# A change to a kernel

A Trainium2 kernel in raw Bass. Each change is traced through the code before it is run; then its result is given, and at the end why.

## The inputs

From the reference program:

~~~python
kernel_name = 'mk_prb_d2_jaxref_r8_3b51f5'
~~~

The reference program's inputs, by name, type and shape:

~~~text
L0_attn_x: float32 [1, 2048, 128]
L0_attn_gamma: float32 [128]
L0_attn_w_q: float32 [128, 1024]
L0_attn_w_kv: float32 [128, 2048]
L0_attn_null_kv: float32 [16, 4, 64]
L0_attn_q_scale: float32 [64]
L0_attn_k_scale: float32 [64]
L0_attn_w_out: float32 [1024, 128]
L0_ffn_ln_g: float32 [128]
L0_ffn_ln_b: float32 [128]
L0_ffn_Wr: float32 [128, 7]
L0_ffn_W1: float32 [7, 128, 512]
L0_ffn_W3: float32 [7, 128, 512]
L0_ffn_W2: float32 [7, 512, 128]
L0_ffn_W1s: float32 [128, 512]
L0_ffn_W3s: float32 [128, 512]
L0_ffn_W2s: float32 [512, 128]
L1_attn_W_q: float32 [128, 128]
L1_attn_b_q: float32 [128]
L1_attn_W_k: float32 [128, 128]
L1_attn_b_k: float32 [128]
L1_attn_W_v: float32 [128, 128]
L1_attn_b_v: float32 [128]
L1_attn_W_o: float32 [128, 128]
L1_attn_b_o: float32 [128]
L1_ffn_Wg: float32 [128, 8]
L1_ffn_W1: float32 [8, 128, 512]
L1_ffn_b1: float32 [8, 512]
L1_ffn_W2: float32 [8, 512, 128]
L1_ffn_b2: float32 [8, 128]
~~~

## The kernel

This version passes the check below. Parts that the changes do not touch are left out, as marked.

~~~python
from contextlib import ExitStack
from dataclasses import dataclass
import numpy as np
import concourse.bass as bass
from concourse import mybir
ALU = mybir.AluOpType
ACT = mybir.ActivationFunctionType
F32 = mybir.dt.float32
F16 = mybir.dt.float16
BF16 = mybir.dt.bfloat16
U32 = mybir.dt.uint32
I32 = mybir.dt.int32
AX_X = mybir.AxisListType.X
P = 128
# ... lines 15 to 17 left out
QW = 512
NQB = T // QW
TPQ = QW // P
# ... lines 21 to 43 left out
HPG1 = 4
GROUPS = H1 // HPG1
# ... lines 46 to 95 left out
def prepare(nc, mem, layer, dram, parts=None):
    routed = E - 1 if layer == 0 else E
    capacity = CAP0 if layer == 0 else CAP1
    with ExitStack() as ctx:
        def sb(name, shape, dt=F32):
            return ctx.enter_context(nc.sbuf_tensor(f"{name}_{layer}", shape, dt))
        def sem(name):
            return ctx.enter_context(nc.semaphore(f"{name}_{layer}"))
# ... lines 104 to 120 left out
        before = sb("before", [P, 2 * NT, E])
# ... lines 122 to 379 left out
        def _(pool):
# ... lines 381 to 385 left out
            if layer == 1:
                pool.memset(mem.values_all[:, :, :, :, :], 1.0).then_inc(values_set, 1)
# ... lines 388 to 393 left out
        def _(act):
# ... lines 395 to 402 left out
            act.activation(small[:, 7, :], small[:, 6, :], ACT.Exp).then_inc(exp_ready, 1)
            if layer == 1:
                act.activation(soft[:, :, :], soft[:, :, :], ACT.Exp).then_inc(exp_ready, 1)
                act.wait_ge(raw_ready, NT)
                act.wait_ge(values_set, 1)
                for a in range(HPG1):
                    v = raw[:, :, 2 * P:3 * P].rearrange("p t (g a d) -> p g t a d", a=HPG1, d=DH1)
                    act.copy(mem.values_all[:, :, :, a, 0:DH1], v[:, :, :, a, :])
                for n in range(2 * PARTS):
                    for half in range(2):
                        u = 2 * n + half
                        act.wait_ge(parts_turned, u + 1)
                        act.copy(part_t[:, n, 2 * QW * half:2 * QW * (half + 1)], ps_t[u % 3]).then_inc(parts_read, 1)
# ... lines 416 to 418 left out
        def _(pe):
# ... lines 420 to 437 left out
            if layer == 1:
# ... lines 439 to 446 left out
                for n in range(2 * PARTS):
                    pe.wait_ge(parts_ready, n + 1)
                    for half in range(2):
                        u = 2 * n + half
                        if u >= 3:
                            pe.wait_ge(parts_read, u - 2)
                        for j in range(NT // 2):
                            mm = pe.transpose(ps_t[u % 3][:, P * j:P * j + P],
                                              part[:, n // PARTS, n % PARTS, NT // 2 * half + j, :], mem.ident_h[:, :])
# ... lines 456 to 481 left out
def experts(nc, mem, layer, dram, beside=None):
    with ExitStack() as ctx:
        def sb(name, shape, dt=F32):
            return ctx.enter_context(nc.sbuf_tensor(f"f_{name}_{layer}", shape, dt))
        def sem(name):
            return ctx.enter_context(nc.semaphore(f"f_{name}_{layer}"))
        def banks(name, n):
            return [ctx.enter_context(nc.psum_tensor(f"f_{name}{k}_{layer}", [P, QW], F32)) for k in range(n)]
# ... lines 490 to 708 left out
                                    ([(result[b][0:odd, whole:whole + 1, :], ps_y[b][0:odd, P * whole:P * whole + D])] if odd else [])):
                    ins = dve.tensor_copy(here.rearrange("p c d -> p (c d)"), there)
                ins.then_inc(y_read, 1)
            def add_shared(q):
                dve.wait_ge(down_done, q + 1)
                acc = mem.acc[:, TPQ * q:TPQ * q + TPQ, :].rearrange("p t d -> p (t d)")
                dve.tensor_tensor(acc, ps_y[q % 2][:, :], acc, ALU.add).then_inc(y_read, 1)
            def step(i, blocks):
                places = places_of(i, blocks) if is_along(i) else None
                def along(count):
                    for _ in range(count if places else 0):
                        beside.vector(dve, next(places), units)
                for n in range(blocks):
                    g = i * step_blocks + n
                    for f in range(FC):
                        if f == 1 and is_block(g + 1):
                            turn_x(g + 1, (n + 1) % 2)
                        if gated:
                            gate_unit(n % 2, width, f, g * FC + (shared * FC + f + 1))
                        along(1 if f != 1 or n == 0 else 1 + TPQ)
                        if f == FC - 1 and n > 0:
                            take((n - 1) % 2, g + shared, i * (per * row_dmas) + ((n - 1) // 2 + 1) * row_dmas)
                along(TPQ)
                take((blocks - 1) % 2, g + (shared + 1), i * (per * row_dmas) + ((blocks - 1) // 2 + 1) * row_dmas)
            if beside:
                beside.clear(dve)
            dve.memset(result[0][:, 0, 0:1], 0.0).then_inc(y_read, 2)
            dve.memset(result[0][:, 0, 1:2], 0.0).then_inc(stored[0], row_dmas)
            dve.memset(result[1][:, 0, 0:1], 0.0).then_inc(stored[1], row_dmas)
            for q in range(shared):
                for f in range(FC):
                    gate_unit(q % 2, QW, f, FC * q + f + 1)
                    if f == FC - 1 and q > 0:
                        add_shared(q - 1)
            if gated:
                add_shared(NQB - 1)
            turn_x(0, 0)
            run(dve, step)
SLOTS0 = [(qb, kb) for qb in range(NQB) for kb in range(TPQ * qb + TPQ)]
NS0 = len(SLOTS0)
KT0 = NT + 1
ENDS0 = [SLOTS0.index((qb, TPQ * qb + TPQ - 1)) for qb in range(NQB)]
LATE0 = [c for c in range(NCH) if CHUNKS[c][0] >= NT - TPQ]
EARLY0 = [[c for c in range(NCH) if CHUNKS[c][0] // TPQ == qb] for qb in range(NQB - 1)]
QK_UNITS0 = NT // 2
V_UNITS0 = (KT0 + TPQ - 1) // TPQ
WINDOW = 32
WPC = QW // WINDOW
NW = NULLS + T // WINDOW
TAB_W = KT0 + NQB * NW
NPROB = 4
RING0 = 3
PAIR_LOADS0 = 4
ZEROED0 = 12
NEWTON = 3
NEWTON_STEPS = 3 + 3 * NEWTON
EARLY_AT0 = {0: (20, 23), 1: (24, 31), 2: (31, NS0 - 1)}
MAX_AT0 = [[("late", c) for c in part] for part in spread(LATE0, 0, len(LATE0) - 1, NS0)]
for qb0, (begin, end) in EARLY_AT0.items():
    for slot0, part0 in enumerate(spread(EARLY0[qb0], begin, end, NS0)):
        MAX_AT0[slot0] += [("early", c) for c in part0]
NULLS_AT0 = len(LATE0) + 4
class Ahead0:
    def __init__(self, qk):
        self.qk = {qk + u: u for u in range(QK_UNITS0)}
        self.square = {qk + 2 * g + 2: g for g in range(NQB)}
        self.sum = {qk + 2 * g + 3: g for g in range(NQB)}
        self.newton = {qk + 2 * NQB + 2 + k: (k,) for k in range(NEWTON + 1)}
        self.norm = {qk + 2 * NQB + NEWTON + 3 + g: g for g in range(NQB)}
# ... lines 778 to 784 stand in the diff
V_AT0 = {2 + u: u for u in range(V_UNITS0)}
TRANS_AT0 = {2 * g + 1: g for g in range(NQB)}
def raws0(first, last, x):
    if x >= 2 or last:
        return []
    if first and x == 0:
        return [(1, FIRST0), (2, AFTER_FIRST0)]
    return [(x + 2, NEXT0)]
NEG_AT0 = {len(LATE0) - 1: (0, NQB - 1)} | {end: (1, qb) for qb, (_, end) in EARLY_AT0.items()}
TURN_AT0 = {1: (0, 2), 17: (0, NQB - 1), 25: (1, 0), 33: (1, 1)}
DEN_AT0 = {(end + 2) % NS0: qb for qb, end in enumerate(ENDS0)}
TAKE_AT0 = {(end + 3) % NS0: qb for qb, end in enumerate(ENDS0)}
INVERT_AT0 = {(end + 4) % NS0: qb for qb, end in enumerate(ENDS0)}
SPREAD_AT0 = {(end + 5) % NS0: qb for qb, end in enumerate(ENDS0)}
SCALE_AT0 = {(end + 6) % NS0: qb for qb, end in enumerate(ENDS0)}
OUT_AT0 = {(end + 7) % NS0: qb for qb, end in enumerate(ENDS0)}
TAIL0 = 8
@dataclass
class Unit:
    kind: str
    what: tuple
    at: int
    num: int
    acts: bool
    nth: int
    free: tuple
class Ring0:
    def __init__(self, last=None):
        self.at, self.counts = 0, [0, 0]
        self.last = list(last or [None] * RING0)
    def put(self, kind, what, acts=False):
        bank = self.at % RING0
        unit = Unit(kind, what, self.at, sum(self.counts), acts, self.counts[acts], self.last[bank])
        self.last[bank] = (acts, unit.nth)
        self.at += 1
        self.counts[acts] += 1
        return unit
    def skip(self):
        self.at += 1
    def carried(self):
        assert self.at % RING0 == 0
        return [(acts, nth - self.counts[acts]) for acts, nth in self.last]
def mask_half(mem, a, h, start, stop):
    rows = slice(P // 2 * a, P // 2 * a + P // 2)
    if a != h:
        return mem.swapped[rows, 0:P], mem.swapped[rows, P + start:P + stop]
    if start < P:
        return mem.ident_b[rows, :], mem.mask_qb[rows, start:stop]
    return mem.ident_b[rows, :], mem.mask_kb[rows, start - P:stop - P]
def mask_queries(pe, mem, blocks):
    for h in range(2):
        lo, last = P // 2 * h, []
        for a in range(2):
            select, mask = mask_half(mem, a, h, lo, P)
            last.append(pe.matmul(blocks[a][:, lo:P], select, mask, start=False, stop=h == 1))
    return last
def mask_keys(pe, mem, blocks, lo, hi):
    for h in range(2):
        end = min(hi, P + P // 2) if h == 0 else hi
        for a in range(2):
            select, mask = mask_half(mem, a, h, P + lo, P + end)
            mm = pe.matmul(blocks[a][:, 0:end - lo], select, mask, start=False, stop=h == 1)
    return mm
HALF_LOADS0 = 6
def prologue0():
    ring = Ring0()
    out = [ring.put("qk", (0, u), True) for u in range(QK_UNITS0)]
    out += [ring.put("v", (0, u), True) for u in range(V_UNITS0)]
    out += [ring.put("trans", (0, k, g)) for g in range(NQB) for k in range(2)]
    out += [ring.put("nulls", (0, a)) for a in range(2)]
    for qb in range(NQB - 1):
# ... lines 856 to 932 left out
def attention0(nc, mem, dram):
    with ExitStack() as ctx:
        def sb(name, shape, dt=F32):
            return ctx.enter_context(nc.sbuf_tensor(f"a0_{name}", shape, dt))
        def sem(name):
            return ctx.enter_context(nc.semaphore(f"a0_{name}"))
# ... lines 939 to 944 left out
        newton = sb("newton", [P, 2, NT * 4])
# ... lines 946 to 953 left out
        prob = sb("prob", [P, NPROB, 2, QW])
# ... lines 955 to 968 left out
        ps_st = [ctx.enter_context(nc.psum_tensor(f"a0_st{k}", [P, 2, QW], F32)) for k in range(2)]
        ps_ot = ctx.enter_context(nc.psum_tensor("a0_ot", [P, QW], F32))
# ... lines 971 to 996 left out
        newton_step = sem("newton_step")
# ... lines 998 to 1087 left out
        def _(pe):
# ... lines 1089 to 1092 left out
            def put(unit, base, pair, i):
# ... lines 1094 to 1140 left out
                elif kind == "den":
                    x, qb = what
                    end = ENDS0[qb]
                    pe.wait_ge(added, i * (2 * NS0) + NS0 * x + end + 1 - (NS0 if qb == NQB - 1 else 0))
                    pe.wait_ge(exp_done, i * (2 * NS0) + NS0 * x + end + 1 - (NS0 if qb == NQB - 1 else 0))
                    buf, c0 = end % NPROB, first_col0(0, TPQ - 1)
                    for a in range(2):
                        pe.matmul(bank[64 * a:64 * a + 64, :], ones[:, :], prob_sum[:, qb % 2, a, :], start=True, stop=False)
                    for a in range(2):
                        pe.matmul(bank[64 * a:64 * a + 64, QW - NULLS:QW], ones[:, :], prob[:, buf, a, 0:NULLS],
                                  start=False, stop=False)
                    for a in range(2):
                        mm = pe.matmul(bank[64 * a:64 * a + 64, c0:QW], ones[:, :], prob[:, buf, a, c0:QW],
# ... lines 1154 to 1164 left out
            def scores(x, s):
                qb, kb = SLOTS0[s]
                st = ps_st[s % 2]
                r = kb - TPQ * qb
                c0 = first_col0(qb, kb)
# ... lines 1170 to 1182 left out
                mm = products(kb, c0, slice(QW * qb + c0, QW * qb + QW), r >= 0)
                if r >= 0:
                    skip = NULLS if r == 0 else 0
                    mm = masked(c0, skip, P - skip)
# ... lines 1187 to 1190 left out
            def weighted(x, s):
                qb, kb = SLOTS0[s]
                c0 = first_col0(qb, kb)
                end = kb == TPQ * qb + TPQ - 1
                if end:
                    for a in range(2):
                        pe.matmul(ps_ot[64 * a:64 * a + 64, QW - NULLS:QW], values[x][:, kb + 1, a, :],
                                  prob[:, s % NPROB, a, 0:NULLS], start=False, stop=False)
                for a in range(2):
                    mm = pe.matmul(ps_ot[64 * a:64 * a + 64, c0:QW], values[x][:, kb, a, :], prob[:, s % NPROB, a, c0:QW],
# ... lines 1201 to 1237 left out
        def _(act):
            def take_out(qb, slots, count):
# ... lines 1240 to 1242 left out
                act.activation(out_raw[qb % 2][:, :], ps_ot[:, :], ACT.Copy).then_inc(ot_read, 1)
# ... lines 1244 to 1270 left out
            def step(i, first=False, last=False):
                base = base0(i)
                for n, x, s, one, two in slots0(first, last)[0]:
# ... lines 1274 to 1277 left out
                    if x < 2:
                        qb, kb = SLOTS0[s]
                        c0, r = first_col0(qb, kb), kb - TPQ * qb
                        act.wait_ge(st_full, slots + 1)
                        if n >= NPROB or not first:
                            act.wait_ge(pv_done, slots - NPROB + 1)
                            act.wait_ge(added, slots - NPROB + 1)
                        for a in range(2):
                            at = r + TPQ * (NQB - 1)
                            e = act.activation(prob[:, s % NPROB, a, c0:QW], ps_st[s % 2][:, a, c0:QW], ACT.Exp,
                                               bias=table[x][:, a, at:at + 1])
                            if r == TPQ - 1:
                                e = act.activation(prob[:, s % NPROB, a, 0:NULLS], ps_st[s % 2][:, a, 0:NULLS], ACT.Exp,
                                                   bias=table[x][:, a, at + 1:at + 2])
                        e.then_inc(exp_done, 1)
                    for unit in one + two:
                        if unit.kind == "den":
                            take(unit, base, i * (2 * NQB) + outs_before(*unit.what))
                        elif unit.acts or unit.kind == "trans":
                            take(unit, base)
                    for pair, at in raws0(first, last, x):
                        if s in at.square:
                            g = at.square[s]
                            taken = place0("qk", (pair, 2 * g + 1), first, last).nth + 1
                            squares(2 * i + pair, g, base[2] + taken)
            act.wait_ge(zeroed, ZEROED0)
            for unit in prologue0()[0]:
                if unit.acts or unit.kind == "trans":
                    take(unit, (0, 0, 0))
                    if unit.kind == "qk" and unit.what[1] % 2 == 1:
                        squares(0, unit.what[1] // 2, unit.nth + 1)
            step(0, first=True)
            with act.Fori(1, PAIRS // 2 - 1) as i:
                step(i)
            step(PAIRS // 2 - 1, last=True)
        @block.gpsimd
        def _(pool):
            def add(i, n, x, s, first, last):
                qb, kb = SLOTS0[s]
                r, c0 = kb - TPQ * qb, first_col0(qb, kb)
                slots = i * (2 * NS0) + n
                into = prob_sum[:, qb % 2, :, :]
                here = prob[:, s % NPROB, :, :]
                if kb == 0 or r == TPQ - 1:
                    return
                pool.wait_ge(exp_done, slots + 1)
                if kb == 1:
                    if qb >= 2 or x == 1 or not first:
                        pool.wait_ge(pv_done, slots - s + ENDS0[(qb + 2) % NQB] + 1 - (NS0 if qb < 2 else 0))
                    before = prob[:, (s - 1) % NPROB, :, :]
                    if c0 > 0:
                        pool.tensor_tensor(into[:, :, 0:c0], before[:, :, 0:c0],
                                           ones[:, 0:1].unsqueeze(1).to_broadcast([P, 2, c0]), ALU.mult)
                    pool.tensor_tensor(into[:, :, c0:QW], before[:, :, c0:QW], here[:, :, c0:QW],
                                       ALU.add).then_inc(added, 2)
                else:
                    pool.wait_ge(added, slots)
                    pool.tensor_tensor(into[:, :, c0:QW], into[:, :, c0:QW], here[:, :, c0:QW],
                                       ALU.add).then_inc(added, 2 if r == TPQ - 2 else 1)
            def normalise(pair, g):
                rows = raw[:, TPQ * g:TPQ * g + TPQ, :].rearrange("p t (g d) -> p t g d", d=DH0)
                r = rnorm[:, 4 * TPQ * g:4 * TPQ * (g + 1)].rearrange("p (t g) -> p t g", g=4)
                pool.wait_ge(newton_step, pair * NEWTON_STEPS + NEWTON_STEPS)
                pool.tensor_tensor(rows, rows, r.unsqueeze(3).to_broadcast([P, TPQ, 4, DH0]), ALU.mult).then_inc(qn_done, 1)
            def scale_out(qb, count):
                pool.wait_ge(rden_loaded, 32 * count + 32)
                pool.wait_ge(ot_read, count + 1)
                pool.tensor_tensor(out_t[:, :], out_raw[qb % 2][:, :], rden[:, :], ALU.mult).then_inc(scaled, 1)
# ... lines 1346 to 1351 stand in the diff
                        scale_out(SCALE_AT0[s], i * (2 * NQB) + outs_before(x, SCALE_AT0[s]))
                    ahead = 2 if s == ENDS0[3] else 1
                    if x < 2 and x + ahead < (2 if last else 4) and not (first and x + ahead < 3):
                        for g in POOL_NORM0.get(s, ()):
                            normalise(2 * i + x + ahead, g)
            link = chain(pool, zeroed)
            link(pool.memset(ones[:, :], 1.0))
            link(pool.memset(k_shift[:, :], 0.0))
            for a in range(2):
                link(pool.memset(k_shift[64 * a:64 * a + 1, :], 1.0))
            for x in range(2):
                link(pool.memset(q_shift[x][:, :], 0.0))
                link(pool.memset(k_hi[x][:, KW:P * KT0], 0.0))
                link(pool.memset(k_lo[x][:, KW:P * KT0], 0.0))
                link(pool.memset(values[x][:, NT, :, :], 0.0))
            for c in range(CHOICES):
                pool.indirect_dma_start(back[c // NT][:, c % NT, :], None, mem.expert_out[0][:, :],
                                        bass.IndirectOffsetOnAxis(ap=mem.slot_from[0][:, c:c + 1], axis=0)).then_inc(gathered, 16)
            pool.wait_ge(gathered, 16 * CHOICES)
            for k in range(2):
                weights = mem.weights[0][:, NT * k:NT * k + NT].unsqueeze(2).to_broadcast([P, NT, D])
                pool.tensor_tensor(back[k][:, :, :], back[k][:, :, :], weights, ALU.mult).then_inc(combined, 1)
            for k in range(2):
                pool.wait_ge(combined, k + 2)
                pool.tensor_tensor(mem.acc[:, :, :], mem.acc[:, :, :], back[k][:, :, :], ALU.add).then_inc(combined, 1)
            step(0, first=True)
            with pool.Fori(1, PAIRS // 2 - 1) as i:
                step(i)
            step(PAIRS // 2 - 1, last=True)
        @block.vector
        def _(dve):
            def take(unit, base, pair, i):
                kind, what, bank = unit.kind, unit.what, bank_of(unit)
                dve.wait_ge(ring_full, base[0] + unit.num + 1)
                if kind == "nulls":
                    a = what[1]
                    dve.tensor_copy(maxima[:, :, a, :, 0:NULLS],
                                    bank[:, 0:NULLS * NT].rearrange("p (q j n) -> p q j n", q=NQB, j=TPQ)).then_inc(done_v, 1)
                elif kind == "max":
                    x, a, c = what
                    qt, n, lo, hi = CHUNKS[c]
                    at, count = NULLS + WPC * n, (hi - lo) // WINDOW
                    dve.reduce_max(maxima[:, qt // TPQ, a, qt % TPQ, at:at + count],
                                   bank[:, 0:hi - lo].rearrange("p (w k) -> p w k", k=WINDOW), AX_X).then_inc(done_v, 1)
                elif kind == "trans":
                    x, k, g = what
                    (hi, lo), at = (((q_hi, q_lo), 0), ((k_hi, k_lo), NULLS))[k]
                    cols = slice(at + QW * g, at + QW * g + QW)
                    dve.wait_ge(hi_done, pair * (2 * NQB) + 2 * g + k + 1)
                    dve.scalar_tensor_tensor(out=lo[x % 2][:, cols], in0=bank[:, :], scalar=mem.scales[:, k:k + 1],
                                             in1=hi[x % 2][:, cols], op0=ALU.mult, op1=ALU.subtract).then_inc(done_v, 1)
                elif kind == "turn":
                    qb = what[1]
                    if not (isinstance(pair, int) and pair == 0 and qb < 2):
                        dve.wait_ge(row_loaded[(qb + 2) % NQB], 32 * pair + (32 if qb >= 2 else 0))
                    dve.tensor_copy(max_row[qb % 2][:, :], bank[:, :].bitcast(F16)[0:2 * TPQ, 0:P]).then_inc(done_v, 1)
                elif kind == "out":
                    qb = what[1]
                    acc = mem.acc[:, TPQ * qb:TPQ * qb + TPQ, :].rearrange("p t d -> p (t d)")
                    dve.tensor_tensor(acc, bank[:, :], acc, ALU.add).then_inc(done_v, 1)
            def negate(x, qb, pair, done):
                dve.wait_ge(done_v, done)
                count = NULLS + WPC * (qb + 1)
                at = KT0 + NW * qb
                lift = table[x][:, :, at:at + count].unsqueeze(2).to_broadcast([P, 2, TPQ, count])
                dve.tensor_tensor(level[:, :, :, 0:count], maxima[:, qb, :, :, 0:count], lift, ALU.add).then_inc(neg_step, 1)
                dve.wait_ge(neg_step, pair * NQB + qb + 1)
                dve.reduce_max(neg_max[:, :], level[:, :, :, 0:count].rearrange("p a j n -> p (a j) n"), AX_X,
# ... lines 1420 to 1424 left out
            def inverse_roots(pair, part):
                done = 3 * part
                def link(ins):
                    nonlocal done
                    done += 1
                    ins.then_inc(newton_step, 1)
                    dve.wait_ge(newton_step, pair * NEWTON_STEPS + done)
                half, square = newton[:, 0, :], newton[:, 1, :]
                if part == 0:
# ... lines 1434 to 1438 left out
                    dve.tensor_scalar(half, ssq[:, :], -0.5, None, ALU.mult)
                    link(dve.tensor_scalar(rnorm[:, :].bitcast(I32), square.bitcast(I32), -1.0, float(0x5F3759DF), ALU.mult, ALU.add))
                else:
                    link(dve.tensor_tensor(square, rnorm[:, :], rnorm[:, :], ALU.mult))
                    link(dve.tensor_tensor(square, square, half, ALU.mult))
# ... lines 1444 to 1454 left out
            def step(i, first=False, last=False):
                base = base0(i)
                for n, x, s, one, two in slots0(first, last)[0]:
# ... lines 1458 to 1474 left out
                    for pair, at in raws0(first, last, x):
                        if s in at.sum:
                            sums(2 * i + pair, at.sum[s])
                        for part in at.newton.get(s, ()):
                            inverse_roots(2 * i + pair, part)
                        if at is not NEXT0 and s in at.norm:
# ... lines 1481 to 1502 left out
SLOTS1 = [(qb, kt) for qb in range(NQB) for kt in range(TPQ * qb + TPQ)]
NS1 = len(SLOTS1)
ENDS1 = [SLOTS1.index((qb, TPQ * qb + TPQ - 1)) for qb in range(NQB)]
LAST_QB = NQB - 1
ALL1 = GROUPS * NS1
# ... lines 1508 to 1512 left out
TURN_AT1 = {(s1 + 1) % NS1: (ahead1 if s1 + 1 < NS1 else ahead1 - 1, qb1) for s1, (ahead1, qb1) in NEG_AT1.items()}
# ... lines 1514 to 1521 left out
GROUP_LOADS = HPG1 * HEAD_LOADS1
# ... lines 1523 to 1531 left out
def slots1():
    at, out = TURNS_BEFORE1, []
    for n in range(ALL1 + TAIL1):
        g, s = divmod(n, NS1)
# ... lines 1536 to 1540 left out
        at += HPG1 if chunk else 0
# ... lines 1542 to 1546 left out
        for qb, end in enumerate(ENDS1):
            whose, j = divmod(n - end - OUT_AFTER1, NS1)
# ... lines 1549 to 1551 left out
            for kind, after in (("trans", TRANS_AFTER1), ("proj", PROJ_AFTER1)):
                if n - end - after == NS1 * (GROUPS - 1):
# ... lines 1554 to 1561 left out
def attention1(nc, mem, dram, out, parts):
    with ExitStack() as outer:
        values_all = mem.values_all
        own = first_memory1(outer, nc)
        experts(nc, mem, 1, dram, FirstMaxima(own, dram, parts))
        attend1(nc, mem, dram, out, parts, values_all, own)
def first_memory1(ctx, nc):
# ... lines 1569 to 1573 left out
    own.fold = ctx.enter_context(nc.sbuf_tensor("a1_fold", [P, HPG1 * FOLD1], F32))
    own.maxima = ctx.enter_context(nc.sbuf_tensor("a1_maxima", [P, NQB, HPG1, TPQ, NQB], F32))
# ... lines 1576 to 1586 left out
def load_operands1(sp, own, parts, x, g):
    for a in range(HPG1):
        features = slice(DH1 * (HPG1 * g + a), DH1 * (HPG1 * g + a) + DH1)
# ... lines 1590 to 1592 left out
        sp.dma_start(own.qs[x][at:at + 2 * DH1, :],
                     parts[0, 0:1, features, :].to_broadcast([2, DH1, T])).then_inc(own.loaded[x], 16)
        sp.dma_start(own.ks[x][at:at + 2 * DH1, :], parts[1, 0:2, features, :]).then_inc(own.loaded[x], 16)
        at += 2 * DH1
        sp.dma_start(own.qs[x][at:at + DH1, :], parts[0, 1, features, :]).then_inc(own.loaded[x], 16)
        sp.dma_start(own.ks[x][at:at + DH1, :], parts[1, 0, features, :]).then_inc(own.loaded[x], 16)
def rows_of(a):
    return slice(32 * a, 32 * a + ROWS1)
def quarter(mem, a, h, lo, hi):
    table, rows = mem.turned_tables[(h - a) % HPG1], slice(32 * a, 32 * a + 32)
    return table[rows, 0:P], table[rows, lo:hi]
def max_heads1(pe, mem, own, x, c, heads, banks, full, done, free):
    qt, _, lo, hi = CHUNKS[c]
    diag = hi == P * (qt + 1)
    for a, bank, before in zip(heads, banks, free):
        if before is not None:
            pe.wait_ge(done, before)
        mm = pe.matmul(bank[:, 0:hi - lo], own.qs[x][rows_of(a), P * qt:P * qt + P], own.ks[x][rows_of(a), lo:hi],
                       start=True, stop=not diag)
        if not diag:
            mm.then_inc(full, 1)
    if diag:
        for h in range(4):
            for a, bank in zip(heads, banks):
                select, mask = quarter(mem, a, h, P + 32 * h, 2 * P)
                mm = pe.matmul(bank[:, hi - lo - P + 32 * h:hi - lo], select, mask, start=False, stop=h == 3)
                if h == 3:
                    mm.then_inc(full, 1)
def max_reduce1(dve, own, a, c, bank, full, wanted, done):
    qt, n, lo, hi = CHUNKS[c]
    dve.wait_ge(full, wanted)
    dve.reduce_max(own.maxima[:, qt // TPQ, a, qt % TPQ, n:n + 1], bank[:, 0:hi - lo], AX_X).then_inc(done, 1)
class FirstMaxima:
    def __init__(self, own, dram, parts):
        self.own, self.dram, self.parts = own, dram, parts
    def gpsimd(self, pool):
        set_units1(pool, self.own, 1)
    def clear(self, dve):
        set_units1(dve, self.own, 0)
        dve.memset(self.own.zero_row[:, :].bitcast(F32), 0.0).then_inc(self.own.zeroed[0], 1)
    def sync(self, sp, x):
        if x == 0:
            sp.dma_start(self.own.fold[:, :], self.dram["fold"]).then_inc(self.own.fixed_loaded, 16)
            sp.dma_start(self.own.w_out[:, :], self.dram["w_out1"]).then_inc(self.own.fixed_loaded, 16)
        sp.wait_ge(self.own.zeroed[x], 3 - x)
        load_operands1(sp, self.own, self.parts, x, x)
    def pairs(self, unit, units):
        every = [(n, c, half) for n, c in enumerate(EARLY1) for half in range(2)]
        return every[len(every) * unit // units:len(every) * (unit + 1) // units]
    def tensor(self, pe, mem, unit, units):
        own = self.own
        if unit == 0:
            pe.wait_ge(own.loaded[0], 16 * GROUP_LOADS)
        for n, c, half in self.pairs(unit, units):
            a = 2 * half
            before = HPG1 * n + a
            max_heads1(pe, mem, own, 0, c, (a, a + 1), own.ps_mx, own.mx_full, own.mx_done,
                       (before - 1, before) if before > 0 else (None, None))
    def vector(self, dve, unit, units):
        own = self.own
        for n, c, half in self.pairs(unit, units):
            for a in (2 * half, 2 * half + 1):
                max_reduce1(dve, own, a, c, own.ps_mx[a % 2], own.mx_full, HPG1 * n + a + 1, own.mx_done)
def attend1(nc, mem, dram, out, parts, values_all, own):
    with ExitStack() as ctx:
        def sb(name, shape, dt=F32):
            return ctx.enter_context(nc.sbuf_tensor(f"a1_{name}", shape, dt))
        def sem(name):
# ... lines 1661 to 1666 stand in the diff
        normed = sb("normed", [P, TPQ, D])
        normed_t = sb("normed_t", [P, QW])
        neg_wide = sb("neg_wide", [P, HPG1 * TPQ])
        neg_max = sb("neg_max", [P, HPG1 * TPQ], F16)
        max_row = [sb(f"max_row{k}", [HPG1 * TPQ, P], F16) for k in range(2)]
        back = sb("back", [P, CHOICES, D])
# ... lines 1673 to 1678 stand in the diff
        st_full = sem("st_full")
        exp_done = sem("exp_done")
        pv_done = sem("pv_done")
        ot_read = sem("ot_read")
        neg_step = sem("neg_step")
        neg_ready = sem("neg_ready")
        ring_full = sem("ring_full")
        ring_done = sem("ring_done")
        row_loaded = [sem(f"row_loaded{qb}") for qb in range(NQB)]
        fin_step = sem("fin_step")
        norm_ready = sem("norm_ready")
        stored = sem("stored")
        block = ctx.enter_context(nc.Block())
        def bank_of(at):
            return ring[at % RING1]
# ... lines 1694 to 1699 stand in the diff
        def _(sp):
            def turn_row(g, qb, done):
                sp.wait_ge(ring_done, done)
                for a in range(HPG1):
                    sp.dma_start(qs[g % 2][32 * a:32 * a + 1, QW * qb:QW * qb + QW].rearrange("o (t p) -> o t p", p=P),
                                 max_row[qb % 2][TPQ * a:TPQ * a + TPQ, :]).then_inc(row_loaded[qb], 16)
            for qb in range(TURNS_BEFORE1):
                turn_row(0, qb, qb + 1)
            for slot in slots1():
                for kind, (g, qb), at in slot.others:
                    if kind == "turn":
                        turn_row(g, qb, at + 1)
                    if kind == "proj":
                        sp.wait_ge(ring_done, at + 1)
                        sp.dma_start(out[QW * qb:QW * qb + QW, :].rearrange("(t p) d -> p t d", p=P),
                                     mem.acc[:, TPQ * qb:TPQ * qb + TPQ, :]).then_inc(stored, 16)
                if slot.s == 0 and 1 <= slot.g < GROUPS - 1:
                    sp.wait_ge(exp_done, 2 * NS1 * slot.g)
                    load_operands1(sp, own, parts, (slot.g + 1) % 2, slot.g + 1)
# ... lines 1719 to 1724 stand in the diff
                                        bass.IndirectOffsetOnAxis(ap=mem.slot_from[1][:, c:c + 1], axis=0)).then_inc(gathered, 16)
            pool.wait_ge(gathered, 16 * CHOICES)
            weights = mem.weights[1][:, :].unsqueeze(2).to_broadcast([P, CHOICES, D])
            pool.tensor_tensor(back[:, :, :], back[:, :, :], weights, ALU.mult).then_inc(combined, 1)
            for k in range(2):
                pool.wait_ge(combined, k + 1)
                pool.tensor_tensor(mem.acc[:, :, :], mem.acc[:, :, :], back[:, NT * k:NT * k + NT, :],
                                   ALU.add).then_inc(combined, 1)
        @block.tensor
        def _(pe):
            turned_at = {}
            def wait_bank(at):
                if at >= RING1:
                    pe.wait_ge(ring_done, at - RING1 + 1)
            def turn(g, qb, at):
                pe.wait_ge(neg_ready, nth_block(g, qb) + 1)
                wait_bank(at)
                pe.transpose(bank_of(at)[:, :].bitcast(F16)[0:HPG1 * TPQ, 0:P], neg_max[:, :],
                             mem.ident_h[:, :]).then_inc(ring_full, 1)
            def maxima_of(chunk, half):
                g, c, at = chunk
                places = range(at + 2 * half, at + 2 * half + 2)
                max_heads1(pe, mem, own, g % 2, c, MAX_ORDER1[2 * half:2 * half + 2], [bank_of(p) for p in places],
                           ring_full, ring_done, [p - RING1 + 1 if p >= RING1 else None for p in places])
            def scores(g, s, half):
                (qb, kt), c0 = SLOTS1[s], first_col(s)
                diag = kt >= TPQ * qb
                two = (2 * half, 2 * half + 1)
                for a in two:
                    mm = pe.matmul(ps_st[half][:, a % 2, :], ks[g % 2][rows_of(a), P * kt:P * kt + P],
                                   qs[g % 2][rows_of(a), QW * qb:QW * qb + QW], start=True, stop=not diag)
                for h in range(4 if diag else 0):
                    for a in two:
                        wide = 32 * h + 32
                        select, mask = quarter(mem, a, h, 3 * P, 3 * P + wide)
                        mm = pe.matmul(ps_st[half][:, a % 2, c0:c0 + wide], select, mask, start=False, stop=h == 3)
# ... lines 1761 to 1772 stand in the diff
                bank = bank_of(at)
                if kind == "turn":
                    turn(g, qb, at)
                    return
                wait_bank(at)
                if kind == "out":
                    block, j = divmod(qb, TPQ)
                    pe.wait_ge(ot_read, nth_block(g, block) + 1)
                    mm = pe.matmul(bank[:, 0:HPG1 * FOLD1], sums[:, block % 2, P * j:P * j + P], own.fold[:, :],
                                   start=True, stop=True)
                elif kind == "trans":
                    pe.wait_ge(norm_ready, qb + 1)
                    turned_at[qb] = at
                    for j in range(TPQ):
                        mm = pe.transpose(bank[:, P * j:P * j + P], normed[:, j, :], mem.ident[:, :])
                elif kind == "proj":
                    pe.wait_ge(ring_done, turned_at[qb] + 1)
                    for j in range(TPQ):
                        mm = pe.matmul(bank[:, P * j:P * j + P], normed_t[:, P * j:P * j + P], own.w_out[:, :],
                                       start=True, stop=True)
                mm.then_inc(ring_full, 1)
            pe.wait_ge(own.fixed_loaded, 32)
            for qb in range(TURNS_BEFORE1):
                turn(0, qb, qb)
            for slot in slots1():
                n, g, s = slot.n, slot.g, slot.s
                if slot.chunk:
                    buffer, c, _ = slot.chunk
                    if buffer != g and c == EARLY1[0]:
                        pe.wait_ge(loaded[buffer % 2], 16 * GROUP_LOADS * (buffer // 2 + 1))
                    maxima_of(slot.chunk, 0)
                if n < ALL1:
                    if s == 0:
                        pe.wait_ge(loaded[g % 2], 16 * GROUP_LOADS * (g // 2 + 1))
                    if SLOTS1[s][1] == 0:
                        pe.wait_ge(row_loaded[SLOTS1[s][0]], 16 * HPG1 * (g + 1))
                    for half in range(2):
                        if n >= 1:
                            pe.wait_ge(exp_done, 2 * n - 1 + half)
                        scores(g, s, half)
                if slot.chunk:
                    maxima_of(slot.chunk, 1)
                for kind, (whose, qb), at in slot.others:
                    unit(kind, whose, qb, at)
                if 1 <= n <= ALL1:
                    weighted(n - 1)
        @block.scalar
        def _(act):
# ... lines 1821 to 1833 stand in the diff
            take_out(ALL1, LAST_QB)
        @block.vector
        def _(dve):
            def negate(g, qb, done_sem, all_done):
                dve.wait_ge(done_sem, all_done)
                view = maxima[:, qb, :, :, 0:qb + 1].rearrange("p a j c -> p (a j) c")
                dve.reduce_max(neg_wide[:, :], view, AX_X, negate=True).then_inc(neg_step, 1)
                dve.wait_ge(neg_step, nth_block(g, qb) + 1)
                dve.tensor_scalar(neg_max[:, :], neg_wide[:, :], 1.0 / SHIFT_UNIT1, None, ALU.mult).then_inc(neg_ready, 1)
            def turn(g, qb, at):
                dve.wait_ge(ring_full, at + 1)
                two_ago = nth_block(g, qb) - 2
                if two_ago >= 0:
                    dve.wait_ge(row_loaded[two_ago % NQB], 16 * HPG1 * (two_ago // NQB + 1))
                dve.tensor_copy(max_row[qb % 2][:, :], bank_of(at)[:, :].bitcast(F16)[0:HPG1 * TPQ, 0:P]).then_inc(ring_done, 1)
            def normalise(qb, taken):
                dve.wait_ge(ring_done, taken)
                tiles = slice(TPQ * qb, TPQ * qb + TPQ)
                view = heads[:, tiles, :].rearrange("p t (h f) -> p t h f", f=FOLD1)
                dve.reciprocal(rden[:, :, :], view[:, :, :, DH1]).then_inc(fin_step, 1)
                dve.wait_ge(fin_step, qb + 1)
                dve.tensor_tensor(normed[:, :, :].rearrange("p t (h f) -> p t h f", f=DH1), view[:, :, :, 0:DH1],
                                  rden[:, :, :].unsqueeze(3).to_broadcast([P, TPQ, H1, DH1]), ALU.mult).then_inc(norm_ready, 1)
            def unit(kind, g, qb, at):
                if kind == "turn":
                    turn(g, qb, at)
                    return
                bank = bank_of(at)
                dve.wait_ge(ring_full, at + 1)
                if kind == "out":
                    wide = HPG1 * FOLD1
                    dve.tensor_copy(heads[:, qb, wide * g:wide * g + wide], bank[:, 0:wide]).then_inc(ring_done, 1)
                    if g == GROUPS - 1 and qb % TPQ == TPQ - 1:
                        normalise(qb // TPQ, at + 1)
                elif kind == "trans":
                    dve.tensor_copy(normed_t[:, :], bank[:, :]).then_inc(ring_done, 1)
                elif kind == "proj":
                    acc = mem.acc[:, TPQ * qb:TPQ * qb + TPQ, :].rearrange("p t d -> p (t d)")
                    if qb == 0:
                        dve.wait_ge(combined, 3)
                    dve.tensor_tensor(acc, acc, bank[:, :], ALU.add).then_inc(ring_done, 1)
            for qb in range(TURNS_BEFORE1):
                negate(0, qb, own.mx_done, HPG1 * len(EARLY1))
                turn(0, qb, qb)
            for slot in slots1():
                if slot.chunk:
                    _, c, at = slot.chunk
                    for p, a in enumerate(MAX_ORDER1):
                        max_reduce1(dve, own, a, c, bank_of(at + p), ring_full, at + p + 1, ring_done)
                    if slot.s in NEG_AT1:
                        ahead, qb = NEG_AT1[slot.s]
                        negate(slot.g + ahead, qb, ring_done, at + HPG1)
                for kind, (whose, qb), at in slot.others:
                    unit(kind, whose, qb, at)
def build(nc, dram, out, phases="0af1AFs"):
    mem = Memory()
    with ExitStack() as ctx:
        def sb(name, shape, dt=F32):
            return ctx.enter_context(nc.sbuf_tensor(name, shape, dt))
        mem.acc = sb("acc", [P, NT, D])
        mem.y = sb("y", [P, NT, D])
        mem.hT = sb("hT", [P, T])
        mem.yaT = sb("yaT", [P, KW])
        mem.vecs = sb("vecs", [P, 3])
        mem.slot_to = [sb(f"slot_to{n}", [P, CHOICES], U32) for n in range(2)]
        mem.slot_from = [sb(f"slot_from{n}", [P, CHOICES], U32) for n in range(2)]
        mem.weights = [sb(f"weights{n}", [P, CHOICES]) for n in range(2)]
        mem.expert_in = [nc.dram_tensor(f"expert_in{n}", (SLOTS[n] + 2 * T, D), F32).ap() for n in range(2)]
        mem.expert_out = [nc.dram_tensor(f"expert_out{n}", (SLOTS[n], D), F32).ap() for n in range(2)]
# ... lines 1903 to 1932 left out
        mem.values_all = sb("values_all", [P, GROUPS, NT, HPG1, 32])
# ... lines 1934 to 1941 left out
def constants():
# ... lines 1943 to 1967 left out
    fold = np.zeros((P, HPG1 * FOLD1), f)
    for a in range(HPG1):
# ... lines 1970 to 2018 left out
~~~

## The check

Each version is built for the chip and then run in the instruction-level simulator with its race detector on. The run must end, and the outputs must be finite and agree with the reference within bounds. A version can fail by a data race, a semaphore race, a deadlock, NaN or inf, wrong values, a read of memory that it has not written, or a refusal by the build. The simulator fills memory that was never written with NaN and refuses most reads of bytes that still belong to an earlier tile.

## Change 1, to the kernel above

~~~diff
--- before.py
+++ after.py
@@ -778,7 +778,7 @@
 FIRST0 = Ahead0(0)
 AFTER_FIRST0 = Ahead0(19)
 NEXT0 = Ahead0(9)
-NEXT0.newton = {ENDS0[2]: (0, 1), ENDS0[2] + 1: (2, 3)}
+NEXT0.newton = {ENDS0[2]: (0,), ENDS0[2] + 1: (1, 2, 3)}
 POOL_NORM0 = {ENDS0[3]: (0, 1), ENDS0[0]: (2, 3)}
 FIRST_V_AT0 = {QK_UNITS0 + u: u for u in range(V_UNITS0)}
 FIRST_TRANS_AT0 = {15 + g: g for g in range(NQB)}
@@ -1346,6 +1346,8 @@
             def step(i, first=False, last=False):
                 for n in range(2 * NS0 + (TAIL0 if last else 0)):
                     x, s = divmod(n, NS0)
+                    if s == ENDS0[2] + 2 and x + 2 < (2 if last else 4):
+                        pool.wait_ge(newton_step, (2 * i + x + 2) * NEWTON_STEPS + NEWTON_STEPS)
                     if x < 2:
                         add(i, n, x, s, first, last)
                     if s in SCALE_AT0 and is_born(x, SCALE_AT0[s], first):
@@ -1661,6 +1663,7 @@
             return ctx.enter_context(nc.semaphore(f"a1_{name}"))
         qs, ks, maxima = own.qs, own.ks, own.maxima
         prob = sb("prob", [P, 2, HPG1, QW])
+        prob_diag = sb("prob_diag", [P, TPQ - 1, HPG1, QW])
         sums = sb("sums", [P, 2, QW])
         heads = sb("heads", [P, NT, H1 * FOLD1])
         rden = sb("rden", [P, TPQ, H1])
@@ -1673,6 +1676,7 @@
         ps_st = [ctx.enter_context(nc.psum_tensor(f"a1_st{k}", [P, 2, QW], F32)) for k in range(2)]
         ps_ot = ctx.enter_context(nc.psum_tensor("a1_ot", [P, QW], F32))
         ring = own.ps_mx + [ctx.enter_context(nc.psum_tensor("a1_mx2", [P, QW], F32))]
+        left_zero = sem("left_zero")
         gathered = sem("gathered")
         combined = sem("combined")
         loaded = own.loaded
@@ -1694,6 +1698,10 @@
         def first_col(s):
             qb, kt = SLOTS1[s]
             return max(P * (kt - TPQ * qb), 0)
+        def prob_of(n):
+            qb, kt = SLOTS1[n % NS1]
+            r = kt - TPQ * qb
+            return prob_diag[:, r - 1, :, :] if r > 0 else prob[:, n % 2, :, :]
         def nth_block(g, qb):
             return NQB * g + qb
         @block.sync
@@ -1719,6 +1727,7 @@
             sp.wait_ge(stored, 16 * NQB)
         @block.gpsimd
         def _(pool):
+            pool.memset(prob_diag[:, :, :, :], 0.0).then_inc(left_zero, 1)
             for c in range(CHOICES):
                 pool.wait_ge(exp_done, 2 * (GATHER_FROM1 + GATHER_EVERY1 * c))
                 pool.indirect_dma_start(back[:, c, :], None, mem.expert_out[1][:, :],
@@ -1761,12 +1770,12 @@
                 mm.then_inc(st_full, 1)
             def weighted(m):
                 g, s = divmod(m, NS1)
-                (qb, kt), c0 = SLOTS1[s], first_col(s)
+                qb, kt = SLOTS1[s]
                 pe.wait_ge(exp_done, 2 * m + 2)
                 if kt == 0 and m > 0:
                     pe.wait_ge(ot_read, nth_block(g, qb))
                 for a in range(HPG1):
-                    mm = pe.matmul(ps_ot[32 * a:32 * a + 32, c0:QW], values_all[:, g, kt, a, :], prob[:, m % 2, a, c0:QW],
+                    mm = pe.matmul(ps_ot[32 * a:32 * a + 32, :], values_all[:, g, kt, a, :], prob_of(m)[:, a, :],
                                    start=kt == 0, stop=kt == TPQ * qb + TPQ - 1)
                 mm.then_inc(pv_done, 1)
             def unit(kind, g, qb, at):
@@ -1821,13 +1830,14 @@
             def take_out(n, qb):
                 act.wait_ge(pv_done, n)
                 act.activation(sums[:, qb % 2, :], ps_ot[:, :], ACT.Copy).then_inc(ot_read, 1)
+            act.wait_ge(left_zero, 1)
             for n in range(ALL1):
                 (qb, kt), c0 = SLOTS1[n % NS1], first_col(n % NS1)
                 for half in range(2):
                     act.wait_ge(st_full, 2 * n + half + 1)
                     if half == 0 and n >= 2:
                         act.wait_ge(pv_done, n - 1)
-                    act.activation(prob[:, n % 2, 2 * half:2 * half + 2, c0:QW], ps_st[half][:, :, c0:QW], ACT.Exp,
+                    act.activation(prob_of(n)[:, 2 * half:2 * half + 2, c0:QW], ps_st[half][:, :, c0:QW], ACT.Exp,
                                    scale=SCALE1).then_inc(exp_done, 1)
                 if kt == 0 and n > 0:
                     take_out(n, (qb - 1) % NQB)
~~~

### Trace

1. Hunks in order.
 - `NEXT0.newton` becomes slot ENDS0[2] → part 0 and ENDS0[2]+1 → parts 1, 2, 3. It touches DVE order and `newton_step`.
 - The Pool `step` in `attention0` gains a wait on `newton_step`.
 - `attend1` gains the SBUF tensor `prob_diag` [128, 3, 4, 512] F32.
 - `left_zero` is a new semaphore.
 - `prob_of(n)` chooses between `prob_diag[:, r-1]` and `prob[:, n % 2]`.
 - Pool memsets `prob_diag` and increments `left_zero`.
 - `weighted` multiplies all 512 columns instead of c0:QW.
 - ScalarE waits for `left_zero` and writes `prob_of(n)`.

2. Constants. `EARLY_AT0` has keys 0, 1, 2 over NQB - 1 blocks, so NQB = 4, and TPQ = 512 / 128 = 4. `SLOTS0` holds 4 + 8 + 12 + 16 = 40 slots, and ENDS0 = [3, 11, 23, 39]. NEWTON_STEPS = 3 + 9 = 12. QK_UNITS0 = NT // 2 = 8.

3. Do the moved Newton parts break the order within a pair? `inverse_roots` sets `done = 3 * part`, and each link waits on its own count. Parts 0, 1, 2, 3 still run in ascending order on DVE, now at slots 23 and 24. The last sum for `NEXT0` sits at 9 + 2·3 + 3 = 18, ahead of 23. Twelve increments per pair remain. The first read of `rnorm` by Pool is in `normalise`, behind its own wait for 12 more. The reshuffle itself is harmless.

4. The new Pool wait runs at `s == ENDS0[2] + 2`, slot 25, when `x + 2 < (2 if last else 4)`. For a middle step i, x = 0, it wants (2i + 2)·12 + 12, that is, pair 2i+2 finished. `raws0` gives `(x + 2, NEXT0)` there, and DVE finishes that pair at slot 24. DVE at slot 24 should need nothing that Pool does at slot 25 or later. With x = 1 the same holds for pair 2i+3. In the last step the bound 2 is never met, so no wait is issued.

5. The first step, x = 0, is different. `raws0` returns `[(1, FIRST0), (2, AFTER_FIRST0)]`. Pair 2 follows `AFTER_FIRST0 = Ahead0(19)`, which the diff does not change. Its Newton slots are qk + 2·NQB + 2 + k = 19 + 8 + 2 + k = 29, 30, 31, 32. Pool at slot 25 waits for `newton_step` ≥ (0 + 0 + 2)·12 + 12 = 36. Pair 0 in the prologue should give 12 and pair 1 (slots 10 to 13) brings 24. The value 36 comes only with part 3 of pair 2, which DVE issues at slot 32.

6. Can DVE reach slot 32 while Pool stands at slot 25? First, ScalarE. Pool's wait comes before `add` of slot 25. Slot 24 is kb = 0 of qb = 3, where `add` returns without an increment, and the `then_inc(added, 2)` for slots 24 and 25 belongs to kb = 1, slot 25. Counting: block 0 adds 2 + 2 for slots 1 and 2 (kb = 2 is r = 2), in all 4. The later blocks bring 12 and then 24 in the same way. So `added` stands at 24.
   ScalarE at n = 28 runs `act.wait_ge(added, slots - NPROB + 1)` = 28 - 4 + 1 = 25. That is not met, and ScalarE stops there with exps 0 to 27 issued.

7. Next, PE. `weighted` for slot 28 needs its exp, and `ps_st` has only two buffers. Scores for slot 30 write `ps_st[0]`, whose previous contents (slot 28) ScalarE has not read. The exact wait in `scores` is in lines left out, but no correct version can pass that point without the read. So PE does not get beyond about slot 29 or 30.

8. Next, DVE's own needs before part 3. `OUT_AT0` is {(end + 7) % 40}, so block 2 has its "out" unit at 23 + 7 = 30. DVE takes it with `dve.wait_ge(ring_full, base[0] + unit.num + 1)`. That unit folds the scaled output `out_t`, which Pool produces in `scale_out` at `SCALE_AT0` = 23 + 6 = 29. Pool slot 29 lies behind the blocked slot 25. `is_born` is not printed, but block 2 of x = 0 ended at slot 23 of this very step, so its output exists at slot 29.
   The maxima also press on it: `EARLY_AT0[1]` is (24, 31) and `EARLY_AT0[2]` starts at 31, so DVE takes "max" units whose PE products come after the stalled scores.
   Parts of pair 2 at slots 31 and 32 therefore follow a DVE wait that only a freed Pool or PE could satisfy.

9. Does some other route raise `newton_step` to 36? Its increments come from DVE's `link` alone in the printed code, and `NEXT0` is not used at x = 0 of the first step. The cycle closes: Pool slot 25 waits for DVE slot 32, DVE waits at slot 30 for PE, and PE waits for Pool's `scaled` and, through ScalarE, for Pool's `added`.

10. Remaining places. Size of `prob_diag`: 3·4·512·4 = 24,576 bytes per partition. The total cannot be formed from the printed lines, and the overall SBUF fit stays open.
    Is every column that PE reads written? For r > 0, columns 0:c0 come from the memset and c0:512 from the exp. For r ≤ 0, c0 = 0 and `prob[:, n % 2]` is filled in full. ScalarE waits `left_zero` before the first exp, and PE waits `exp_done` 2m + 2, so the memset precedes PE's read.

11. Reuse of `prob_diag[r-1]`: the next write comes one query block later, at least four slots on, and `act.wait_ge(pv_done, n - 1)` covers `weighted(n-2)`. The zero columns contribute 0, and `start=kt == 0` still opens the group over the whole width. The operands stay F32 in SBUF with output in PSUM, legal for PE. Pool memsets SBUF, not PSUM. The layer-1 half closes.

12. Weighing: the layer-1 rewrite traces as sound. The added Pool wait was placed to suit `NEXT0` and also fires in the first step for pair 2, whose Newton steps come later by `AFTER_FIRST0`. That stall occurs on every schedule, since every queue involved is in order, and it comes before layer 1 starts. A space refusal at build would come earlier but nothing printed points to it. The forecast is a deadlock in `attention0`, first step, around slots 25 to 30.

Verdict before the run: it deadlocks (chance of passing: 4 in 100).

### Result

The version deadlocked.

~~~text
DeadlockException: Deadlock detected!
simulate(): machine quiescent with 54 timeline(s) still parked — deadlock:
  core 0 I-10911: parked on SemWait { wait: SyncWait { sync_type: semaphore, id: 164, ant_name: Some("a0_newton_step"), wait_mode: sem_ge_imm, wait_value: Some(36), wait_reg: None }, receive_overhead_ns: 8 }
  core 0 I-12165: parked on SemWait { wait: SyncWait { sync_type: semaphore, id: 146, ant_name: Some("a0_ring_full"), wait_mode: sem_ge_imm, wait_value: Some(167), wait_reg: None }, receive_overhead_ns: 7 }
  core 0 I-1285: parked on SemWait { wait: SyncWait { sync_type: semaphore, id: 147, ant_name: Some("a0_done_v"), wait_mode: sem_ge_imm, wait_value: Some(141), wait_reg: None }, receive_overhead_ns: 0 }
[cut]
~~~

## Trying a fix

Step 5 found it: I-10911, parked on `a0_newton_step` for 36, is the added Pool wait at slot 25, x = 0 of the first step. The wait must leave out that place, where `AFTER_FIRST0` serves pair 2. `ring_full` 167 and `done_v` 141 are likely downstream.

~~~diff
--- before.py
+++ after.py
@@ -1347,5 +1347,5 @@
                 for n in range(2 * NS0 + (TAIL0 if last else 0)):
                     x, s = divmod(n, NS0)
-                    if s == ENDS0[2] + 2 and x + 2 < (2 if last else 4):
+                    if s == ENDS0[2] + 2 and x + 2 < (2 if last else 4) and not (first and x == 0):
                         pool.wait_ge(newton_step, (2 * i + x + 2) * NEWTON_STEPS + NEWTON_STEPS)
                     if x < 2:
~~~

The remaining waits concern pairs that use `NEXT0`, whose part 3 stands at slot 24, before Pool's slot 25. In the first step Pool does not normalise pair 2, because `x + ahead < 3` excludes it, so no read loses its order. No tensor or semaphore is added. The risk is a left-out DVE dependence at slots 23 and 24, or a fault in the layer-1 half that the deadlock hid; both look small. Chance of passing: 90 in 100.

The patched version passed the check.

The passing run confirms that leaving out this one wait removes the deadlock; the patched version was not run on a chip. The patch cures the fault. It gives up only the added wait for pair 2 at x = 0 of the first step, where Pool's `normalise` is not called for that pair. That `ring_full` 167 and `done_v` 141 lie downstream stays likely, as it rests on left-out lines. The layer-1 hunks passed only together.

## Why change 1 failed

The code decides it: a wait must not stand ahead of work on its own queue that the awaited increments need. Before the change `normalise` alone waited on `newton_step` in Pool, under the guard `not (first and x + ahead < 3)`, which keeps pair 2 out of Pool. A chip would hang as well, since the Trainium skill's page "Debugging Trainium Hangs" lists unsatisfiable semaphore waits as a cause.

The trace in hindsight. Steps 4 to 6 decided it, and their counts hold when recounted. Steps 7 to 9 rest partly on left-out lines: the wait in `scores`, `is_born`, and PE's wait for `scaled`. That DVE waits at slot 30 is a guess, and an earlier early-maxima unit may be what holds it. The patched version settles the open SBUF fit and, for the simulator only, the layer-1 rewrite.

To carry over. When a wait is added to a software-pipelined step, evaluate its target slot for every trip, the first and the last included, under that trip's own schedule table, and check that the awaited increments do not depend on work queued behind the wait.
